# A change to a kernel

A Trainium2 kernel in Tile. Each change is traced through the code before it is run; then its result is given, and at the end why.

## The inputs

From the reference program:

~~~python
kernel_name = 'mk_macaron_d1_jaxref_r8_032874'
_drawn_inputs = setup_inputs
def setup_inputs(seed: int=0):
    np.random.seed(seed)
    _w = jnp.asarray
    def _L0_attn_setup():
        import jax, jax.numpy as jnp
        import numpy as np
        BATCH, SEQ, D_MODEL, N_HEADS, D_HEAD = (2, 256, 256, 16, 128)
        ATTN_SCALE = np.sqrt(D_HEAD).astype(np.float32)
        IGNORE = jnp.float32(-100000.0)
        key = jax.random.key(seed)
        ks = jax.random.split(key, 5)
        init = 1.0 / np.sqrt(D_MODEL)
        return {'x': jax.random.normal(ks[0], (BATCH, SEQ, D_MODEL), jnp.float32), 'W_Q': jax.random.normal(ks[1], (N_HEADS, D_MODEL, D_HEAD), jnp.float32) * init, 'W_K': jax.random.normal(ks[2], (N_HEADS, D_MODEL, D_HEAD), jnp.float32) * init, 'W_V': jax.random.normal(ks[3], (N_HEADS, D_MODEL, D_HEAD), jnp.float32) * init, 'W_O': jax.random.normal(ks[4], (N_HEADS, D_HEAD, D_MODEL), jnp.float32) * init, 'b_Q': jnp.zeros((N_HEADS, D_HEAD), jnp.float32), 'b_K': jnp.zeros((N_HEADS, D_HEAD), jnp.float32), 'b_V': jnp.zeros((N_HEADS, D_HEAD), jnp.float32), 'b_O': jnp.zeros((D_MODEL,), jnp.float32)}
    _L0_attn_in = _L0_attn_setup()
    def _L0_ffn_setup():
        import jax, jax.numpy as jnp
        import numpy as np
        H = 256
        E = 8
        TOP_K = 2
        I_MOE = 176
        I_SH = 704
        BS, NT = (2, 64)
        key = jax.random.key(seed)
        ks = jax.random.split(key, 7)
        s = lambda d: (1.0 / np.sqrt(d)).astype(np.float32)
        return {'hidden_states': jax.random.normal(ks[0], (BS, NT, H), jnp.float32), 'gate_w': jax.random.normal(ks[1], (E, H), jnp.float32) * s(H), 'w1': jax.random.normal(ks[2], (E, 2 * I_MOE, H), jnp.float32) * s(H), 'w2': jax.random.normal(ks[3], (E, H, I_MOE), jnp.float32) * s(I_MOE), 'shared_gate_up_w': jax.random.normal(ks[4], (2 * I_SH, H), jnp.float32) * s(H), 'shared_down_w': jax.random.normal(ks[5], (H, I_SH), jnp.float32) * s(I_SH), 'shared_gate_w': jax.random.normal(ks[6], (1, H), jnp.float32) * s(H)}
    _L0_ffn_in = _L0_ffn_setup()
    _d = {'L0_attn_x': _L0_attn_in['x'], 'L0_attn_W_Q': _L0_attn_in['W_Q'], 'L0_attn_W_K': _L0_attn_in['W_K'], 'L0_attn_W_V': _L0_attn_in['W_V'], 'L0_attn_W_O': _L0_attn_in['W_O'], 'L0_attn_b_Q': _L0_attn_in['b_Q'], 'L0_attn_b_K': _L0_attn_in['b_K'], 'L0_attn_b_V': _L0_attn_in['b_V'], 'L0_attn_b_O': _L0_attn_in['b_O'], 'L0_ffn_gate_w': _L0_ffn_in['gate_w'], 'L0_ffn_w1': _L0_ffn_in['w1'], 'L0_ffn_w2': _L0_ffn_in['w2'], 'L0_ffn_shared_gate_up_w': _L0_ffn_in['shared_gate_up_w'], 'L0_ffn_shared_down_w': _L0_ffn_in['shared_down_w'], 'L0_ffn_shared_gate_w': _L0_ffn_in['shared_gate_w']}
    _x0 = _d['L0_attn_x']
    _d['L0_attn_x'] = jax.random.normal(jax.random.fold_in(jax.random.key(seed), 1), (4, 256, 256), dtype=_x0.dtype)
    del _x0
    return _d
def setup_inputs(seed=0):
    import zlib
    import numpy as np
    out = dict(_drawn_inputs(seed))
    spreads = {'L0_attn_b_Q': (0.0, 0.1),
     'L0_attn_b_K': (0.0, 0.1),
     'L0_attn_b_V': (0.0, 0.1),
     'L0_attn_b_O': (0.0, 0.1)}
    factors = {}
    for name, (base, spread) in spreads.items():
        noise = np.random.default_rng([zlib.crc32(name.encode()), seed]).standard_normal(out[name].shape)
        drawn = base * np.exp(spread * noise) if base else spread * noise
        out[name] = jnp.asarray(drawn.astype(out[name].dtype))
    for name, factor in factors.items():
        out[name] = (out[name] * factor).astype(out[name].dtype)
    return out
~~~

## The kernel

This version passes the check below. Parts that the changes do not touch are left out, as marked.

~~~python
import math
from contextlib import ExitStack
import concourse.bass as bass
import concourse.tile as tile
from concourse import mybir
from concourse.masks import make_identity
from concourse._compat import with_exitstack
F32 = mybir.dt.float32
F32R = mybir.dt.float32r
BF16 = mybir.dt.bfloat16
I32 = mybir.dt.int32
AF = mybir.ActivationFunctionType
ALU = mybir.AluOpType
AX = mybir.AxisListType
P = 128
B, S, D = 4, 256, 256
H, DH = 16, 128
E, IM, ISH = 8, 176, 704
NT = B * S // P
TPB = 4
NB = NT // TPB
TB = TPB * P
DC = D // P
GU = 2 * IM
REST = IM - P
HALF = 64
NSC = ISH // P
# ... lines 28 to 39 stand in the diff
    ctx: ExitStack,
    tc: tile.TileContext,
    x,
    w_route,
    w_gu,
    w_down,
    w_sgu,
    w_sdown,
    w_heads,
# ... lines 49 to 52 left out
):
    nc = tc.nc
    const = ctx.enter_context(tc.tile_pool(name="const", bufs=1))
    work = ctx.enter_context(tc.tile_pool(name="work", bufs=2))
    small = ctx.enter_context(tc.tile_pool(name="small", bufs=1))
    psum = ctx.enter_context(tc.tile_pool(name="psum", bufs=2, space=bass.MemoryType.PSUM))
    dram = ctx.enter_context(tc.tile_pool(name="dram", bufs=1, space=bass.MemoryType.DRAM))
    def ps_a(name):
        return psum.tile([P, 512], F32, tag="a", name=name, bufs=4)
    def ps_b(name):
# ... lines 63 to 70 stand in the diff
        size = math.prod(shape)
        if dtype == BF16:
            size //= 2
        v = area[:, start : start + size]
        if dtype is not None:
            v = v.bitcast(dtype)
        if len(shape) == 2:
            v = v.rearrange("p (a b) -> p a b", b=shape[1])
        elif len(shape) == 3:
            v = v.rearrange("p (a b c) -> p a b c", b=shape[1], c=shape[2])
        return v
    W = DC * GH * DH
    m = {}
    def area(name, phase, size, dtype):
        return work.tile([P, size], dtype, tag=name, name=f"{name}_{phase}", bufs=1)
    def area_a(phase):
        t = area("area_a", phase, E * DC * GU, F32R)
# ... lines 88 to 95 left out
    def area_b(phase):
        t1 = area("area_b1", phase, 6 * TB, F32R)
        t2 = area("area_b2", phase, 5 * TB, F32 if phase == 2 else F32R)
        if phase != 2:
            m["hid"] = [carve((t1, t2)[i // 6], i % 6 * TB, [TB]) for i in range(11)]
            return
        m["wqk1"] = [[carve(t1, (q * 2 + i) * W, [DC, GH * DH]) for i in range(2)] for q in range(2)]
        m["z"].append([carve(t1, 4 * W + i * TB, [TB]) for i in range(2)])
        m["v"] = [carve(t2, 2 * b * TB, [TPB, GH * DH]) for b in range(2)]
        m["aT"] = [carve(t2, 4 * TB, [3 * P])]
    def area_c(phase):
        t1 = area("area_c1", phase, 2688, F32 if phase == 2 else F32R)
        t2 = area("area_c2", phase, 1536, F32)
        if phase == 2:
            m["q"] = [carve(t1, b * TB, [TB]) for b in range(2)]
            m["k"] = [carve(t1, (2 + b) * TB, [TB]) for b in range(2)]
            m["aT"].append(carve(t1, 4 * TB, [3 * P]))
            m["s"] = [carve(t2, b * 3 * P, [3, P]) for b in range(4)]
            return
# ... lines 115 to 122 stand in the diff
        m["at"] = carve(t2, 1024, [2, NT, E])
    xt = [keep(f"x{blk}", [P, TPB, D]) for blk in range(NB)]
    def load_x(blk, t0, t1):
        rows = slice((blk * TPB + t0) * P, (blk * TPB + t1) * P)
        nc.sync.dma_start(xt[blk][:, t0:t1, :], x[rows, :].rearrange("(t p) d -> p t d", p=P))
    cst = keep("cst", [P, sum(CONSTS.values())])
    part, at = {}, 0
    for name, size in CONSTS.items():
        part[name] = cst[:, at : at + size]
        at += size
    ident = part["ident"]
# ... lines 134 to 149 stand in the diff
    def router_weights():
        raw = staged("wr_raw", [P, DC, E + 1], w_route, nc.sync)
        split(raw, wr[0][:, :, : E + 1], wr[1][:, :, : E + 1])
    wsgu = [keep(f"wsgu{i}", [P, 11, DC, P], F32R) for i in range(2)]
    def sgu_weights(c):
        n = slice(c, min(c + 2, 11))
        raw = staged(f"sgu{c}", [P, n.stop - n.start, DC, P], w_sgu[:, n], nc.sync)
        split(raw, wsgu[0][:, n], wsgu[1][:, n])
    wsdown = [keep(f"wsdown{i}", [P, NSC + 1, D], F32R) for i in range(2)]
    def sdown_weights(c):
        n = slice(c, c + 2)
        raw = staged(f"sdown{c}", [P, 2, D], w_sdown[:, n], nc.sync)
        split(raw, wsdown[0][:, n], wsdown[1][:, n])
    one8 = keep("one8", [P, E])
    nc.gpsimd.memset(one8, 1.0)
    ones = keep("ones", [P, P], BF16)
    nc.gpsimd.memset(ones, 1.0)
    hid = [keep(f"hid{i}", [P, 2 * P]) for i in range(2)]
# ... lines 168 to 171 left out
    before = keep("before", [P, P], BF16)
    def gu_weights(n, e, lo_eng):
        raw = staged(f"w1_{n}_{e}", [P, DC * GU], w_gu[:, e, :], nc.sync)
        if n == 1:
            nc.scalar.copy(w1hi[:, e], raw)
        lo_eng.tensor_tensor(m["w1lo"][:, e], raw, w1hi[:, e], ALU.subtract)
    def down_weights(e, lo_eng):
        raw = staged(f"w2_{e}", [P, 2, D], w_down[e], nc.sync)
        split(raw, w2[0][:, e], w2[1][:, e], lo_eng)
    def passes(ps, ws, xs, start, stop):
        for i, (a, b) in enumerate(((0, 0), (0, 1), (1, 0))):
            nc.tensor.matmul(ps, ws[a], xs[b], start=start and i == 0, stop=stop and i == 2)
# ... lines 184 to 186 left out
    def stats(blk, n, tt):
        nm = f"{n}_{blk}"
        if tt == 0:
            mvs[blk] = small.tile([P, TPB, 2], F32, tag="mv", name=f"mv_{nm}", bufs=2)
        st = small.tile([P, 6], F32, tag="st", name=f"st_{nm}_{tt}", bufs=4)
        nc.vector.bn_stats(st, xt[blk][:, tt, :])
        return lambda: nc.vector.bn_aggr(mvs[blk][:, tt, :], st)
    def root(blk, n):
        rss[blk] = rs = small.tile([P, TPB], F32, tag="rs", name=f"rs_{n}_{blk}", bufs=2)
        nc.vector.tensor_scalar(rs, mvs[blk][:, :, 1], LN_EPS, None, ALU.add)
        nc.gpsimd.tensor_tensor(rs, rs, half, ALU.pow)
    def measure(blk, n):
        for f in [stats(blk, n, tt) for tt in range(TPB)]:
            f()
        root(blk, n)
    def norm(blk, n):
        xn[n, blk] = t = work.tile([P, TPB, D], F32, tag="xn", name=f"xn_{n}_{blk}", bufs=1)
        for tt in range(TPB):
            nc.vector.tensor_scalar(
                t[:, tt, :], xt[blk][:, tt, :], mvs[blk][:, tt, 0:1], rss[blk][:, tt : tt + 1],
                ALU.subtract, ALU.mult,
# ... lines 208 to 214 stand in the diff
        for dc in range(DC):
            for tt in range(TPB):
                nc.tensor.transpose(
                    pts[dc][:, tt * P : (tt + 1) * P], xn[n, blk][:, tt, dc * P : (dc + 1) * P], ident
                )
            nc.scalar.copy(xT[blk][0][:, dc, :], pts[dc])
            nc.vector.tensor_tensor(xT[blk][1][:, dc, :], pts[dc], xT[blk][0][:, dc, :], ALU.subtract)
    lg = {}
    lT = {}
    def stat(n, name, shape=(P, NT), dt=F32):
        return small.tile(list(shape), dt, tag=name, name=f"{name}_{n}")
    def logits(blk, n):
        pl = ps_b(f"pl_{n}_{blk}")
# ... lines 228 to 234 stand in the diff
        pt = ps_b(f"plt_{n}_{blk}")
        for tt in range(TPB):
            nc.tensor.transpose(
                pt[:, tt * 16 : tt * 16 + E + 1], lT[blk][: E + 1, tt * P : (tt + 1) * P],
                ident[: E + 1, : E + 1],
            )
        nc.vector.tensor_copy(
            lg[n][:, blk * TPB : (blk + 1) * TPB, :],
            pt[:, : TPB * 16].rearrange("p (t e) -> p t e", e=16)[:, :, : E + 1],
        )
    def route(n):
        lo = lg[n][:, :, :E]
        oh = stat(n, "oh", (P, 2, NT, E))
        gates = stat(n, "gates", (P, 3, NT))
        def spread(t):
            return t.unsqueeze(2).to_broadcast([P, NT, E])
        def first_max(src, k, oh_k):
            m = stat(n, f"m{k}")
            nc.vector.tensor_reduce(m, src, AX.X, ALU.max)
            eq = stat(n, "eq", (P, NT, E))
            nc.vector.tensor_tensor(eq, src, spread(m), ALU.is_equal)
            nc.vector.tensor_mul(eq, eq, rank)
            r = stat(n, "r")
            nc.vector.tensor_reduce(r, eq, AX.X, ALU.max)
# ... lines 259 to 264 stand in the diff
        both = stat(n, "both", (P, NT + 1, E), BF16)
        nc.vector.memset(both[:, NT, :], 0.0)
        nc.vector.tensor_tensor(both[:, :NT, :], oh[:, 0], oh[:, 1], ALU.add)
        nc.vector.tensor_sub(gates[:, 0, :], m1, m2)
        nc.vector.tensor_sub(gates[:, 1, :], m2, m1)
        nc.vector.tensor_copy(gates[:, 2, :], lg[n][:, :, E])
        nc.scalar.activation(gates, gates, AF.Tanh, scale=0.5)
        nc.vector.tensor_scalar(gates, gates, 0.25, 0.25, ALU.mult, ALU.add)
        yield gates, None, None
        pr = ps_b(f"pr_{n}")
        nc.tensor.matmul(
            pr[:, : (NT + 1) * E], before, both.rearrange("p t e -> p (t e)"), start=True, stop=False
        )
        for t in range(NT):
            nc.tensor.matmul(
                pr[:, (t + 1) * E : (NT + 1) * E].rearrange("p (t e) -> p t e", e=E),
                ones,
                both[:, t : t + 1, :].to_broadcast([P, NT - t, E]),
# ... lines 283 to 288 left out
        nc.vector.tensor_tensor(
            more, pr3[:, NT, :].unsqueeze(2).to_broadcast([P, E, NT]), thr, ALU.is_gt
        )
        nt_e = stat(n, "nt_e", (P, E))
        nc.vector.tensor_reduce(nt_e, more, AX.X, ALU.add)
        end = stat(n, "end", (P, E))
        nc.vector.tensor_tensor_scan(end, one8, nt_e, 0.0, ALU.mult, ALU.add)
        first = stat(n, "first", (P, E))
        nc.vector.tensor_sub(first, end, nt_e)
        nc.vector.scalar_tensor_tensor(
            rk, first.unsqueeze(1).to_broadcast([P, NT, E]), float(P), pr3[:, :NT, :],
            ALU.mult, ALU.add,
        )
        atk = m["at"]
        nc.vector.tensor_tensor(
            atk, oh, rk.unsqueeze(1).to_broadcast([P, 2, NT, E]), ALU.mult
        )
# ... lines 306 to 311 stand in the diff
        nc.vector.tensor_scalar(split_i[:, 1], slot_i, P - 1, None, ALU.bitwise_and)
# ... lines 313 to 321 stand in the diff
                place[:, ts].unsqueeze(2).to_broadcast([P, NT, P]),
                part["iota"].unsqueeze(1).to_broadcast([P, NT, P]),
                ALU.is_equal,
            )
        past = m["past"]
        nc.vector.tensor_tensor(
            past, parts[:, 0].unsqueeze(2).to_broadcast([P, 2 * NT, J]),
# ... lines 329 to 341 stand in the diff
            nc.tensor.matmul(
# ... lines 343 to 353 stand in the diff
            part["edge"][0:1].unsqueeze(2).to_broadcast([1, J, E]), ALU.is_le,
        )
        ex = stat(n, "ex", (1, J))
# ... lines 357 to 377 stand in the diff
        nc.scalar.copy(t[0], pt3)
        nc.vector.tensor_tensor(t[1], pt3, t[0], ALU.subtract)
    w1f = w1hi.rearrange("p e i -> p (e i)")
    w2f = [w.rearrange("p e c d -> p (e c d)") for w in w2]
    chosen = {}
    def expert_b(n, j, expert):
        if j % 4 == 0:
            n4 = min(4, SLOT_TILES - j)
            _, vals = nc.values_load_multi_w_load_instructions(
                expert[0:1, j : j + n4], engines=[mybir.EngineType.PE], min_val=0, max_val=E - 1,
                skip_runtime_bounds_check_because="a count of ones, cut at E - 1",
# ... lines 389 to 392 left out
        pg = ps_a(f"pg_{n}_{j}")
        for dc in range(DC):
# ... lines 395 to 403 left out
        nc.vector.tensor_mul(
            h[:, P:].rearrange("p (i r) -> p i r", i=2)[:, :, :REST],
            sl[:, P:].unsqueeze(1).to_broadcast([P, 2, REST]),
            pg[:, IM + P : GU].unsqueeze(1).to_broadcast([P, 2, REST]),
        )
    def expert_c(n, j):
        ph = ps_c(f"ph_{n}_{j}")
        for c in range(2):
            nc.tensor.transpose(
                ph[:, c * P : (c + 1) * P], hid[j % 2][:, c * P : (c + 1) * P], ident
            )
        t = m["hT"][j % 3]
        nc.scalar.copy(t.rearrange("p c t -> p (c t)"), ph[:, : 2 * P])
        nc.vector.tensor_tensor(m["hL"][j % 3], ph[:, :P], t[:, 0, :], ALU.subtract)
        nc.vector.tensor_tensor(t[HALF:, 1, :], ph[HALF:, P : 2 * P], t[HALF:, 1, :], ALU.subtract)
    def expert_d(n, j):
        e = chosen[j]
        py = ps_a(f"py_{n}_{j}")
        at = [bass.ds(e * (2 * D) + c * D, D) for c in range(2)]
        t = m["hT"][j % 3]
# ... lines 424 to 485 stand in the diff
        for i in range(2):
            nc.tensor.matmul(
                po[:, :D], m["hid"][0][:, cols], wsdown[i][:, NSC, :], start=i == 0, stop=False
            )
        for c in range(NSC):
            passes(
                po[:, :D], [t[:, cols] for t in m["hid"][2 * c + 1 : 2 * c + 3]],
                [w[:, c, :] for w in wsdown], False, c == NSC - 1,
            )
        xx = xt[blk][:, tt, :]
        t = blk * TPB + tt
        nc.vector.scalar_tensor_tensor(xx, po[:, :D], gates[:, 2, t : t + 1], xx, ALU.mult, ALU.add)
    bqkv = keep("bqkv", [P, 3, H])
    bq, bk, bv = (bqkv[:, i, :] for i in range(3))
    bo = keep("bo", [P, D])
    def biases():
        nc.sync.dma_start(bqkv, b_qkv)
        nc.sync.dma_start(bo, b_o.partition_broadcast(P))
# ... lines 504 to 512 stand in the diff
        h = g * GH + j
        w = m[f"wqk{g % 2}"]["qk".index(name)]
        pp = ps_a(f"p{name}_{blk}_{h}")
        for dc in range(DC):
            passes(
                pp, [t[:, dc, j * DH : (j + 1) * DH] for t in w], [t[:, dc, :] for t in xT[blk]],
                dc == 0, dc == DC - 1,
            )
        if name == "q":
            nc.scalar.activation(m["q"][i % 2], pp, AF.Identity, bias=bq[:, h : h + 1])
        else:
            nc.vector.tensor_scalar(m["k"][i % 2], pp, bk[:, h : h + 1], None, ALU.add)
    def values(i, b):
        g, blk, _ = units[i]
        pv = ps_a(f"pv_{blk}_{g}_{b}")
        for k in range(2):
            cols = slice((2 * b + k) * P, (2 * b + k + 1) * P)
# ... lines 530 to 538 left out
    def scores(i, b):
        o = b * S
        nm = f"{i}_{b}"
        q, k = m["q"][i % 2], m["k"][i % 2]
        ps = ps_b(f"ps_{nm}")
# ... lines 544 to 567 left out
    def turn_scores(i, b):
        pt = ps_c(f"pt_{i}_{b}")
# ... lines 570 to 577 left out
        g, blk, j = units[i]
# ... lines 579 to 590 left out
    def project_out(i, b):
        g, blk, _ = units[i]
# ... lines 593 to 600 left out
        xx = xt[blk][:, 2 * b : 2 * b + 2, :].rearrange("p t d -> p (t d)")
        nc.vector.tensor_add(xx, po, xx)
    def attention_step(i, extra=()):
        extra = dict(extra)
# ... lines 605 to 624 left out
                values(nxt, b)
        others(0)
        turn_scores(i, 0)
        turn_scores(i, 1)
        do(3)
        others(1)
        do(4)
        weigh(i)
# ... lines 633 to 660 stand in the diff
            "turn": lambda blk: turn(blk, n),
            "logits": lambda blk: logits(blk, n),
            "lturn": lambda blk: logits_turn(blk, n),
            "route": lambda _: routing(),
            "fetch": lambda _: first_fetches(),
            "a": lambda j: expert_a(n, j),
        }
        def planned(plan):
            return {
# ... lines 670 to 692 stand in the diff
        return plan
    def heads(g, *names):
        return [lambda n=n: load_head(g, n) for n in names]
    def splits(g, *names):
        return [lambda n=n: split_head(g, n) for n in names]
    for area_x in (area_a, area_b, area_c):
        area_x(1)
    load_x(0, 0, 2)
    load_x(0, 2, 4)
    measure(0, 1)
# ... lines 703 to 754 stand in the diff
    project(0, "k")
    values(0, 0)
    for tt in range(TPB):
        state1["come"](TPB + tt)
# ... lines 759 to 773 stand in the diff
                1: [(2, splits(g + 1, "k")), (5, heads(g + 1, "v"))],
                2: [(2, splits(g + 1, "v"))],
                3: [],
            }[r])
        if g > 0 and r == 0:
            also(extra, [(4, heads(g, "o"))])
        if g > 0 and r == 1:
            also(extra, [(1, splits(g, "o"))])
        if i == last:
            extra = {
# ... lines 784 to 830 stand in the diff
    from concourse.bass_utils import run_bass_kernel_spmd
    a = {n.removeprefix("L0_"): np.asarray(v) for n, v in inputs.items()}
    w1 = a["ffn_w1"].transpose(2, 0, 1)
    w1 = w1.reshape(DC, P, E, GU).transpose(1, 2, 0, 3)
    sgu = a["ffn_shared_gate_up_w"]
    g, u = sgu[:ISH], sgu[ISH:]
    n = NSC * P
    chunks = np.stack([g[:n].reshape(NSC, P, D), u[:n].reshape(NSC, P, D)], axis=1)
    sgu = np.concatenate([chunks.reshape(2 * n, D), g[n:], u[n:]], axis=0)
    sgu = sgu.reshape(2 * NSC + 1, P, DC, P).transpose(3, 0, 2, 1)
    route = np.concatenate([a["ffn_gate_w"], a["ffn_shared_gate_w"]], axis=0)
    w2 = a["ffn_w2"].transpose(0, 2, 1)
    rest = np.pad(w2[:, P:], ((0, 0), (0, HALF - REST), (0, 0)))
    down = np.stack([w2[:, :P], np.concatenate([rest, rest], axis=1)], axis=2)
    sdown = a["ffn_shared_down_w"].T
    sdown = np.concatenate([sdown, sdown[n:]], axis=0).reshape(NSC + 1, P, D).transpose(1, 0, 2)
    heads = [
# ... lines 848 to 851 left out
    heads = np.stack(heads, axis=1)
    arrays = {
        "x": a["attn_x"].reshape(B * S, D),
        "w_route": route.T.reshape(DC, P, E + 1).transpose(1, 0, 2),
        "w_gu": w1.reshape(P, E, DC * GU),
# ... lines 857 to 859 left out
        "w_heads": heads,
        "b_qkv": np.stack([a[f"attn_b_{n}"].T for n in "QKV"], axis=1),
        "b_o": a["attn_b_O"],
    }
    row = np.arange(P)
    consts = {
        "ident": np.eye(P),
        "before": row[:, None] < row[None, :],
        "iota": np.tile(row, (P, 1)),
        "mask": np.concatenate([NEG * (row[:, None] < row[None, :] - o) for o in (0, P, 0)], axis=1),
# ... lines 870 to 876 stand in the diff
    nc = bacc.Bacc("TRN2", target_bir_lowering=False, num_devices=1)
    args = [
        nc.dram_tensor(n, v.shape, mybir.dt.from_np(v.dtype), kind="ExternalInput").ap()
# ... lines 880 to 886 stand in the diff
~~~

## The check

Each version is built for the chip and then run in the instruction-level simulator with its race detector on. The run must end, and the outputs must be finite and agree with the reference within bounds. A version can fail by a data race, a semaphore race, a deadlock, NaN or inf, wrong values, a read of memory that it has not written, or a refusal by the build. The simulator fills memory that was never written with NaN and refuses most reads of bytes that still belong to an earlier tile. Tile gives a tile its slot at its first write; tiles of one tag take their slots in the order in which the code first writes them, while other ready work may be reordered; a deadlock over slots is found when the kernel is built.

## Change 1, to the kernel above

~~~diff
--- before.py
+++ after.py
@@ -28,12 +28,17 @@
 GH = 2
 NG = H // GH
 SLOT_TILES = 2 * NT + E - 1
+STEPS = 2 * (11 + TPB)
+SPAN = 2 * B * S
+XG = 6
+STAGES = 4
 NEG = -1.0e30
 LN_EPS = 1e-5
 SCALE = 1.0 / math.sqrt(DH)
 CONSTS = {
     "ident": P, "before": P, "iota": P, "mask": 3 * P, "rank": NT * E, "thr": E * NT,
-    "edge": SLOT_TILES, "tok": 2 * NT,
+    "edge": SLOT_TILES, "tok": 1 + 2 * NT,
+    "spare": SLOT_TILES,
 }
 @with_exitstack
 def tile_macaron(
@@ -63,8 +68,8 @@
         return psum.tile([P, 512], F32, tag="b", name=name)
     def ps_c(name):
         return psum.tile([P, 512], F32, tag="c", name=name)
-    normed = dram.tile([B * S, D], F32, name="normed")
-    results = dram.tile([SLOT_TILES * P, D], F32, name="results")
+    normed = dram.tile([B * S + 1, D], F32, name="normed")
+    results = dram.tile([1 + 2 * SPAN + SLOT_TILES * P, D], F32, name="results")
     def keep(name, shape, dtype=F32):
         return const.tile(list(shape), dtype, tag=name, name=name)
     def carve(area, start, shape, dtype=None):
@@ -115,8 +120,8 @@
         m["xgT"] = [[carve(t1, (b * 2 + i) * D, [DC, P]) for i in range(2)] for b in range(3)]
         m["hT"] = [carve(t1, 1536 + b * 384, [2, P]) for b in range(3)]
         m["hL"] = [carve(t1, 1536 + b * 384 + 256, [P]) for b in range(3)]
-        m["xg"] = [carve(t2, b * D, [D]) for b in range(4)]
-        m["y"] = [carve(t2, 1024 + b * D, [D]) for b in range(2)]
+        m["xg"] = [carve(t2, b * D, [D]) for b in range(XG)]
+        m["back"] = [carve(t2, b * 2 * D, [2, D]) for b in range(XG // 2)]
         J = SLOT_TILES
         m["past"] = carve(t2, 0, [2 * NT, J])
         m["here"] = carve(t2, 2 * NT * J, [2, 2 * NT, J], BF16)
@@ -134,16 +139,18 @@
     mask = part["mask"].rearrange("p (b k) -> p b k", k=P)
     rank = part["rank"].rearrange("p (t e) -> p t e", e=E)
     thr = part["thr"].rearrange("p (e j) -> p e j", e=E)
-    tok = part["tok"].rearrange("p (i t) -> p i t", i=2)
+    spare = part["spare"]
     def split(raw, hi, lo, lo_eng=None):
         nc.scalar.copy(hi, raw)
         (lo_eng or nc.vector).tensor_tensor(lo, raw, hi, ALU.subtract)
     def staged(name, shape, src, queue):
-        t = work.tile(shape, F32, tag="stage", name=name, bufs=3)
+        t = work.tile(shape, F32, tag="stage", name=name, bufs=STAGES)
         queue.dma_start(t, src)
         return t
     half = keep("half", [P, TPB])
     nc.gpsimd.memset(half, -0.5)
+    zero = keep("zero", [1, D])
+    nc.gpsimd.memset(zero, 0.0)
     wr = [keep(f"wr{i}", [P, DC, P], F32R) for i in range(2)]
     for i in range(2):
         nc.gpsimd.memset(wr[i].bitcast(F32), 0.0)
@@ -208,7 +215,7 @@
             )
         if n != 2:
             nc.sync.dma_start(
-                normed[blk * TB : (blk + 1) * TB, :].rearrange("(t p) d -> p t d", p=P), t
+                normed[1 + blk * TB : 1 + (blk + 1) * TB, :].rearrange("(t p) d -> p t d", p=P), t
             )
     def turn(blk, n):
         pts = [ps_b(f"lnp_{n}_{blk}_{dc}") for dc in range(DC)]
@@ -228,7 +235,7 @@
         for dc in range(DC):
             passes(pl, [w[:, dc, :] for w in wr], [t[:, dc, :] for t in xT[blk]], dc == 0, dc == DC - 1)
         lT[blk] = work.tile([P, TB], F32, tag="h", name=f"lT_{n}_{blk}")
-        nc.vector.tensor_copy(lT[blk][: E + 1, :], pl[: E + 1, :])
+        nc.scalar.copy(lT[blk][: E + 1, :], pl[: E + 1, :])
     def logits_turn(blk, n):
         if blk == 0:
             lg[n] = stat(n, "lg", (P, NT, E + 1))
@@ -259,6 +266,7 @@
             nc.vector.tensor_tensor(oh_k, eq, spread(r), ALU.is_equal)
             return m
         m1 = first_max(lo, 1, oh[:, 0])
+        yield gates, None, None
         rest = stat(n, "rest", (P, NT, E))
         nc.vector.scalar_tensor_tensor(rest, oh[:, 0], -3.0e38, lo, ALU.mult, ALU.add)
         m2 = first_max(rest, 2, oh[:, 1])
@@ -306,6 +314,7 @@
         slot_i = stat(n, "slot_i", (P, 2 * NT), I32)
         with nc.allow_low_precision("whole numbers below 4096"):
             nc.vector.tensor_reduce(slot_i, atk.rearrange("p k t e -> p (k t) e"), AX.X, ALU.add)
+        yield gates, None, None
         J = SLOT_TILES
         split_i = stat(n, "split_i", (P, 2, 2 * NT), I32)
         nc.vector.tensor_scalar(split_i[:, 0], slot_i, 7, None, ALU.logical_shift_right)
@@ -313,9 +322,10 @@
         parts = stat(n, "parts", (P, 2, 2 * NT))
         nc.vector.tensor_copy(parts, split_i)
         place = parts[:, 1]
-        yield gates, None, None
         lanes = work.tile([P, 2 * NT, P], BF16, tag="xn", name=f"lanes_{n}", bufs=1)
         for k in range(2):
+            if k:
+                yield gates, None, None
             ts = slice(k * NT, (k + 1) * NT)
             nc.vector.tensor_tensor(
                 lanes[:, ts, :],
@@ -329,13 +339,10 @@
             part["edge"].unsqueeze(1).to_broadcast([P, 2 * NT, J]), ALU.is_equal,
         )
         here = m["here"]
-        nc.vector.tensor_scalar(here[:, 0], past, tok[:, 0, 0:1], None, ALU.mult)
-        for k in range(2):
-            ts = slice(k * NT, (k + 1) * NT)
-            nc.vector.tensor_tensor(
-                here[:, 1, ts, :], past[:, ts], tok[:, 1, :].unsqueeze(2).to_broadcast([P, NT, J]),
-                ALU.mult,
-            )
+        nc.vector.tensor_scalar(here[:, 0], past, part["tok"][:, 0:1], None, ALU.mult)
+        nc.vector.tensor_tensor(
+            here[:, 1], past, part["tok"][:, 1:].unsqueeze(2).to_broadcast([P, 2 * NT, J]), ALU.mult
+        )
         yield gates, None, None
         pi = ps_b(f"pi_{n}")
         for t in range(2 * NT):
@@ -343,11 +350,20 @@
                 pi[:, : 2 * J].rearrange("p (i j) -> p i j", i=2),
                 lanes[:, t, :], here[:, :, t, :], start=t == 0, stop=t == 2 * NT - 1,
             )
-        token = stat(n, "token", (P, J), I32)
-        with nc.allow_low_precision("whole numbers below 1024"):
+        row = stat(n, "row", (P, J), I32)
+        with nc.allow_low_precision("whole numbers below 4096"):
             nc.vector.tensor_reduce(
-                token, pi[:, : 2 * J].rearrange("p (i j) -> p j i", i=2), AX.X, ALU.add
-            )
+                row, pi[:, : 2 * J].rearrange("p (i j) -> p j i", i=2), AX.X, ALU.add
+            )
+        source = stat(n, "source", (P, J), I32)
+        nc.vector.tensor_scalar(source, row, SPAN - 1, None, ALU.bitwise_and)
+        yield gates, None, source
+        rowf = stat(n, "rowf", (P, J))
+        nc.vector.tensor_copy(rowf, row)
+        alone = stat(n, "alone", (P, J))
+        nc.vector.scalar_tensor_tensor(alone, rowf, 0.0, spare, ALU.is_equal, ALU.mult)
+        target = stat(n, "target", (P, J), I32)
+        nc.vector.tensor_tensor(target, rowf, alone, ALU.add)
         done = stat(n, "done", (1, J, E))
         nc.vector.tensor_tensor(
             done, end[0:1].unsqueeze(1).to_broadcast([1, J, E]),
@@ -357,21 +373,21 @@
         nc.vector.tensor_reduce(ex, done, AX.X, ALU.add)
         expert = stat(n, "expert", (1, J), I32)
         nc.vector.tensor_scalar(expert, ex, float(E - 1), None, ALU.min)
-        yield gates, (expert, token), slot_i
-    def fetch(j, token):
+        yield gates, (expert, target), source
+    def fetch(j, source):
         nc.gpsimd.indirect_dma_start(
-            out=m["xg"][j % 4],
+            out=m["xg"][j % XG],
             out_offset=None,
             in_=normed[:, :],
-            in_offset=bass.IndirectOffsetOnAxis(ap=token[:, j : j + 1], axis=0),
-            bounds_check=B * S - 1,
+            in_offset=bass.IndirectOffsetOnAxis(ap=source[:, j : j + 1], axis=0),
+            bounds_check=B * S,
             oob_is_err=True,
         )
     def expert_a(n, j):
         pt = ps_b(f"pxg_{n}_{j}")
         for dc in range(DC):
             nc.tensor.transpose(
-                pt[:, dc * P : (dc + 1) * P], m["xg"][j % 4][:, dc * P : (dc + 1) * P], ident
+                pt[:, dc * P : (dc + 1) * P], m["xg"][j % XG][:, dc * P : (dc + 1) * P], ident
             )
         pt3 = pt[:, :D].rearrange("p (c t) -> p c t", c=DC)
         t = m["xgT"][j % 3]
@@ -424,62 +440,81 @@
         passes(py[:, :D], (t[:, 0, :], m["hL"][j % 3]), [w[:, at[0]] for w in w2f], True, False)
         for i in range(2):
             nc.tensor.matmul(py[:, :D], t[:, 1, :], w2f[i][:, at[1]], start=False, stop=i == 1)
-        nc.scalar.copy(m["y"][j % 2], py[:, :D])
-        nc.sync.dma_start(results[j * P : (j + 1) * P, :], m["y"][j % 2])
+        ys[j] = work.tile([P, D], F32, tag="stage", name=f"y_{n}_{j}", bufs=STAGES)
+        nc.scalar.copy(ys[j], py[:, :D])
+    ys = {}
+    sent = {}
+    def send(n, j, target):
+        sent[n, j] = s = nc.gpsimd.indirect_dma_start(
+            out=results[:, :],
+            out_offset=bass.IndirectOffsetOnAxis(ap=target[:, j : j + 1], axis=0),
+            in_=ys[j],
+            in_offset=None,
+            bounds_check=2 * SPAN + SLOT_TILES * P,
+            oob_is_err=True,
+        )
+        tc.declare_no_dep(s.ins, group=f"sent{n}", reason="the rows differ")
+        tc.add_to_no_dep_group(f"sent{n}", s.ins)
     back = {}
-    def fetch_back(t, n, slot):
-        for k in range(2):
-            if t < 2:
-                g = m["xg"][2 * t + k]
-            else:
-                g = work.tile([P, D], F32, tag="back", name=f"back_{n}_{t}_{k}", bufs=4)
-            back[t, k] = g
-            nc.gpsimd.indirect_dma_start(
-                out=g,
-                out_offset=None,
-                in_=results[:, :],
-                in_offset=bass.IndirectOffsetOnAxis(
-                    ap=slot[:, k * NT + t : k * NT + t + 1], axis=0
-                ),
-                bounds_check=SLOT_TILES * P - 1,
-                oob_is_err=True,
+    def fetch_back(t, n):
+        if t < XG // 2:
+            g = m["back"][t]
+        else:
+            g = work.tile([P, 2, D], F32, tag="stage", name=f"back_{n}_{t}", bufs=STAGES)
+        back[t] = g
+        rows = results[1 : 1 + 2 * SPAN, :].rearrange("(k r) d -> r k d", k=2)
+        load = nc.sync.dma_start(g, rows[t * P : (t + 1) * P])
+        for j in range(SLOT_TILES):
+            tc.add_manual_dep(
+                load.ins, sent[n, j].ins.name,
+                mybir.DependencyInfo(mybir.DependencyClass.Sync, mybir.DependencyReason.DATA),
+                reason="any tile may have a token's results",
             )
     def combine(t, gates):
         xx = xt[t // TPB][:, t % TPB, :]
         for k in range(2):
             nc.vector.scalar_tensor_tensor(
-                xx, back[t, k], gates[:, k, t : t + 1], xx, ALU.mult, ALU.add
-            )
+                xx, back[t][:, k, :], gates[:, k, t : t + 1], xx, ALU.mult, ALU.add
+            )
+    late = []
     def shared_up(blk, n):
         xs = xT[blk]
-        for i, c in enumerate((NSC, *range(NSC))):
-            nm = f"{n}_{blk}_{c}"
-            last = c == NSC
-            ps = []
-            for k in range(1 if last else 2):
-                p = ps_a(f"psh_{nm}_{k}")
-                for dc in range(DC):
-                    passes(
-                        p, [w[:, 2 * c + k, dc, :] for w in wsgu], [t[:, dc, :] for t in xs],
-                        dc == 0, dc == DC - 1,
-                    )
-                ps.append(p)
-                if k == 0 and not last:
-                    yield
-            h = work.tile([P, TB], F32, tag="h", name=f"h_{nm}")
-            hi = m["hid"][0 if last else 2 * c + 1]
-            if last:
-                up = slice(HALF, P)
-                nc.scalar.activation(h[up], ps[0][:HALF], AF.Silu)
-                nc.vector.tensor_mul(h[up], h[up], ps[0][up])
-                nc.vector.tensor_copy(hi[up], h[up])
-                nc.scalar.copy(hi[:HALF], hi[up])
-                nc.vector.tensor_tensor(hi[up], h[up], hi[up], ALU.subtract)
-            else:
-                nc.scalar.activation(h, ps[0], AF.Silu)
-                nc.vector.tensor_mul(h, h, ps[1])
-                split(h, hi, m["hid"][2 * c + 2])
+        def project_up(c, k):
+            p = ps_a(f"psh_{n}_{blk}_{c}_{k}")
+            for dc in range(DC):
+                passes(
+                    p, [w[:, 2 * c + k, dc, :] for w in wsgu], [t[:, dc, :] for t in xs],
+                    dc == 0, dc == DC - 1,
+                )
+            return p
+        def new_h(c):
+            return work.tile([P, TB], F32, tag="h", name=f"h_{n}_{blk}_{c}")
+        def finish_late():
+            while late:
+                late.pop()()
+        pg = project_up(NSC, 0)
+        yield
+        h, hi, up = new_h(NSC), m["hid"][0], slice(HALF, P)
+        nc.scalar.activation(h[up], pg[:HALF], AF.Silu)
+        nc.vector.tensor_mul(h[up], h[up], pg[up])
+        nc.vector.tensor_copy(hi[up], h[up])
+        nc.scalar.copy(hi[:HALF], hi[up])
+        late.append(lambda h=h, hi=hi: nc.vector.tensor_tensor(hi[up], h[up], hi[up], ALU.subtract))
+        for c in range(NSC):
+            pg = project_up(c, 0)
             yield
+            finish_late()
+            h = new_h(c)
+            nc.scalar.activation(h, pg, AF.Silu)
+            pu = project_up(c, 1)
+            yield
+            nc.vector.tensor_mul(h, h, pu)
+            hi, lo = m["hid"][2 * c + 1 : 2 * c + 3]
+            nc.scalar.copy(hi, h)
+            late.append(
+                lambda h=h, hi=hi, lo=lo: nc.vector.tensor_tensor(lo, h, hi, ALU.subtract)
+            )
+        finish_late()
     def shared_down(blk, n, tt, gates):
         cols = slice(tt * P, (tt + 1) * P)
         po = ps_c(f"pso_{n}_{blk}_{tt}")
@@ -504,9 +539,9 @@
     raws = {}
     def load_head(g, name):
         raws[name] = staged(f"w{name}_raw{g}", [P, 2, GH * DH], w_heads[g, "qkvo".index(name)], nc.sync)
-    def split_head(g, name):
+    def split_head(g, name, lo_eng=nc.gpsimd):
         w = {"q": m[f"wqk{g % 2}"][0], "k": m[f"wqk{g % 2}"][1], "v": m["wv"], "o": m["wo"]}[name]
-        split(raws[name], w[0], w[1], nc.gpsimd)
+        split(raws[name], w[0], w[1], lo_eng)
     units = [(g, blk, j) for g in range(NG) for blk in range(NB) for j in range(GH)]
     def project(i, name):
         g, blk, j = units[i]
@@ -633,28 +668,30 @@
         do(5)
     def add_bo(blk):
         nc.vector.tensor_add(xt[blk], xt[blk], bo.unsqueeze(1).to_broadcast([P, TPB, D]))
-    def up_then_down(blk, n, state):
-        yield from shared_up(blk, n)
-        for tt in range(TPB):
-            shared_down(blk, n, tt, state["gates"])
-            yield
+    def shared(n, state):
+        for blk in range(NB):
+            yield from shared_up(blk, n)
+            for tt in range(TPB):
+                shared_down(blk, n, tt, state["gates"])
+                yield
     def weave(main, steps, plan):
-        for i in range(steps):
-            if next(main, main) is main:
-                break
+        for i in steps:
+            next(main)
             for f in plan.get(i, ()):
                 f()
     def ffn(n, ahead, plan, tail_plan):
-        state = {}
+        state = state3 if n == 3 else {}
         def routing():
             if "steps" not in state:
                 state["steps"] = route(n)
-            state["gates"], tiles, state["slot"] = next(state["steps"])
+            state["gates"], tiles, source = next(state["steps"])
+            if source is not None:
+                state["source"] = source
             if tiles:
-                state["expert"], state["token"] = tiles
+                state["expert"], state["target"] = tiles
         def first_fetches():
-            for j in range(4):
-                fetch(j, state["token"])
+            for j in range(XG):
+                fetch(j, state["source"])
         act = {
             "measure": lambda blk: measure(blk, n),
             "norm": lambda blk: norm(blk, n),
@@ -670,23 +707,24 @@
                 k: [f if callable(f) else (lambda f=f: act[f[0]](f[1])) for f in fs]
                 for k, fs in plan.items()
             }
-        count = 11 + TPB
-        weave(up_then_down(0, n, state), count, planned(plan))
-        rest = up_then_down(1, n, state)
-        weave(rest, ahead, {k - count: v for k, v in planned(plan).items()})
+        main = shared(n, state)
+        weave(main, range(ahead), planned(plan))
         J = SLOT_TILES
-        for j in range(J + 2):
-            if j + 4 < J:
-                fetch(j + 4, state["token"])
+        for j in range(J + 3):
             if j < J:
                 expert_b(n, j, state["expert"])
             if 1 <= j <= J:
                 expert_c(n, j - 1)
             if j + 2 < J:
                 expert_a(n, j + 2)
-            if j >= 2:
+            if 2 <= j <= J + 1:
                 expert_d(n, j - 2)
-        weave(rest, count, tail_plan(state))
+            if j >= 3:
+                send(n, j - 3, state["target"])
+            if XG <= j + XG - 1 < J:
+                fetch(j + XG - 1, state["source"])
+        weave(main, range(STEPS - ahead), tail_plan(state))
+        next(main, None)
     def also(plan, more):
         for k, fs in more:
             plan.setdefault(k, []).extend(fs)
@@ -703,52 +741,62 @@
     nc.sync.dma_start(cst[:, :P], consts[:, :P])
     sgu_weights(10)
     router_weights()
-    norm(0, 1)
     sgu_weights(0)
     load_x(1, 0, 4)
     nc.sync.dma_start(cst[:, P:], consts[:, P:])
+    norm(0, 1)
     turn(0, 1)
+    measure(1, 1)
+    nc.sync.dma_start(normed[0:1, :], zero)
+    state1 = {}
+    state3 = {}
     def tail1(state):
-        gates, slot = state["gates"], state["slot"]
+        gates = state["gates"]
         def come(t):
             combine(t, gates)
             stats(t // TPB, 2, t % TPB)()
         state1.update(state, come=come)
         area_a(2)
-        for t in range(TPB):
-            fetch_back(t, 1, slot)
+        for n in "qkvo":
+            load_head(0, n)
+        for t in range(3):
+            fetch_back(t, 1)
+        def prepare(name, *ts):
+            split_head(0, name, nc.vector)
+            for t in ts:
+                fetch_back(t, 1)
         return {
-            0: heads(0, "q", "k", "v"),
-            1: splits(0, "q"),
-            2: splits(0, "k"),
-            3: [lambda: come(0), *splits(0, "v"), *heads(0, "o")],
-            5: [lambda: come(1)],
-            6: splits(0, "o"),
-            7: [lambda: come(2)],
-            8: [lambda: come(3), lambda: root(0, 2)],
-            9: [lambda: [fetch_back(TPB + t, 1, slot) for t in range(TPB)], lambda: norm(0, 2)],
-            10: [lambda: turn(0, 2)],
+            1: [lambda: prepare("q", 3)],
+            2: [lambda: prepare("k", 4)],
+            3: [lambda: prepare("v", 5)],
+            4: [lambda: prepare("o", 6)],
+            5: [lambda: come(0)],
+            6: [lambda: come(1), lambda: come(2)],
+            7: [
+                lambda: come(3), lambda: fetch_back(7, 1), lambda: root(0, 2), lambda: norm(0, 2),
+                lambda: turn(0, 2),
+            ],
         }
-    state1 = {}
     plan = {
-        0: [("measure", 1)],
-        1: [lambda: sgu_weights(2), ("norm", 1)],
-        2: [("turn", 1), ("logits", 0)],
+        0: [("norm", 1)],
+        1: [("turn", 1), lambda: sgu_weights(2)],
+        2: [("logits", 0)],
         3: [lambda: sgu_weights(4), ("lturn", 0)],
         4: [("logits", 1)],
-        5: [lambda: sgu_weights(6), ("lturn", 1)],
-        6: [("route", 0), lambda: nc.vector.tensor_copy(before, part["before"])],
-        7: [lambda: sgu_weights(8)],
-        8: [("route", 0), lambda: sdown_weights(4)],
-        9: [("route", 0), lambda: sdown_weights(0)],
-        10: [lambda: sdown_weights(2)],
+        5: [lambda: sgu_weights(6), ("lturn", 1), lambda: nc.vector.tensor_copy(before, part["before"])],
+        6: [("route", 0), lambda: sdown_weights(4)],
+        7: [("route", 0), lambda: sgu_weights(8)],
+        8: [("route", 0), lambda: sdown_weights(0)],
+        9: [("route", 0), lambda: sdown_weights(2)],
+        11: [("route", 0)],
         12: [("route", 0), ("fetch", 0), biases],
-        16: [("a", 0)],
-        17: [("a", 1)],
+        13: [("route", 0)],
+        20: [("a", 0)],
+        21: [("a", 1)],
     }
-    also(plan, [(3 + e, [lambda e=e: gu_weights(1, e, nc.gpsimd)]) for e in range(E)])
-    also(plan, [(8 + e, [lambda e=e: down_weights(e, nc.vector)]) for e in range(E)])
-    ffn(1, 3, plan, tail1)
+    also(plan, [(k, [lambda e=e: gu_weights(1, e, nc.gpsimd)]) for e, k in enumerate((2, 4, 10, 11, 12, 13, 14, 14))])
+    also(plan, [(k, [lambda e=e: down_weights(e, nc.gpsimd)]) for e, k in enumerate((11, 12, 13, 15, 16, 17, 18, 19))])
+    ffn(1, 22, plan, tail1)
     area_b(2)
     area_c(2)
     project(0, "q")
@@ -759,15 +807,13 @@
     root(1, 2)
     values(0, 1)
     last = len(units) - 1
-    attn_order = tc.manual_schedule(engines={mybir.EngineType.PE, mybir.EngineType.DVE, mybir.EngineType.Activation})
-    attn_order.__enter__()
     for i in range(last + 1):
         g, r = divmod(i, 4)
         extra = {}
         if i == 0:
-            extra = {1: [lambda: norm(1, 2)], 3: [lambda: turn(1, 2)], 5: [lambda: add_bo(0)]}
-        if i == 1:
-            extra = {5: [lambda: add_bo(1)]}
+            extra = {3: [lambda: norm(1, 2)], 5: [lambda: turn(1, 2)]}
+        if i in (3, 4):
+            extra = {5: [lambda: add_bo(i - 3)]}
         if g + 1 < NG:
             also(extra, {
                 0: [(2, heads(g + 1, "q", "k")), (5, splits(g + 1, "q"))],
@@ -784,47 +830,46 @@
                 2: [lambda: measure(0, 3)], 4: [lambda: norm(0, 3)], 5: [lambda: turn(0, 3)]
             }
         attention_step(i, extra)
-    attn_order.__exit__(None, None, None)
     for b in range(2):
         project_out(last - 1, b)
     for area_x in (area_a, area_b, area_c):
         area_x(3)
+    def write(t):
+        nc.sync.dma_start(out[t * P : (t + 1) * P, :], xt[t // TPB][:, t % TPB, :])
     def tail3(state):
-        gates, slot = state["gates"], state["slot"]
+        gates = state["gates"]
         def finish(t):
             combine(t, gates)
-            if t < TPB:
-                write(t)
-        for t in range(NT):
-            fetch_back(t, 3, slot)
+            write(t)
+        for t in range(7):
+            fetch_back(t, 3)
         return {
-            3: [lambda: finish(0)],
-            5: [lambda: finish(1)],
-            6: [lambda: finish(2)],
-            7: [lambda: finish(3)],
-            8: [lambda: finish(4), lambda: write(4)],
-            9: [lambda: finish(5), lambda: write(5)],
-            10: [lambda: finish(6), lambda: write(6)],
-            11: [lambda: finish(7), lambda: write(7)],
+            5: [lambda: finish(0)],
+            6: [lambda: finish(1), lambda: finish(2)],
+            7: [lambda: finish(3), lambda: fetch_back(7, 3)],
         }
-    def write(t):
-        nc.sync.dma_start(out[t * P : (t + 1) * P, :], xt[t // TPB][:, t % TPB, :])
     plan = {
         0: [("measure", 1)],
         1: [("logits", 0)],
-        2: [("norm", 1)],
-        3: [("lturn", 0)],
-        4: [("turn", 1)],
+        2: [("norm", 1), ("lturn", 0)],
+        3: [("turn", 1)],
         5: [("logits", 1)],
         6: [("lturn", 1)],
         7: [("route", 0)],
+        8: [("route", 0)],
         9: [("route", 0)],
         10: [("route", 0)],
-        13: [("route", 0), ("fetch", 0)],
-        15: [("a", 0), ("a", 1)],
+        11: [("route", 0)],
+        12: [("route", 0), ("fetch", 0)],
+        13: [("route", 0)],
+        19: [("a", 0)],
+        20: [("a", 1)],
     }
-    also(plan, [(3 + e, [lambda e=e: gu_weights(3, e, nc.gpsimd)]) for e in range(E)])
-    ffn(3, 3, plan, tail3)
+    also(plan, [(4 + e, [lambda e=e: gu_weights(3, e, nc.gpsimd)]) for e in range(E)])
+    ffn(3, 22, plan, tail3)
+    for t in range(TPB, NT):
+        combine(t, state3["gates"])
+        write(t)
 def kernel(**inputs):
     import numpy as np
     import concourse.bacc as bacc
@@ -870,7 +915,11 @@
         "rank": np.tile(E - np.arange(E), (P, NT)),
         "thr": np.tile(P * np.arange(NT), (P, E)),
         "edge": np.tile(np.arange(SLOT_TILES), (P, 1)),
-        "tok": np.concatenate([row[:, None].repeat(NT, axis=1), np.tile(P * np.arange(NT), (P, 1))], axis=1),
+        "tok": np.concatenate(
+            [1 + row[:, None], np.tile(np.concatenate([P * np.arange(NT), SPAN + P * np.arange(NT)]), (P, 1))],
+            axis=1,
+        ),
+        "spare": 1 + 2 * SPAN + row[:, None] + P * np.arange(SLOT_TILES),
     }
     arrays["consts"] = np.concatenate([consts[n] for n in CONSTS], axis=1).astype(np.float32)
     arrays = {f"in_{n}": np.ascontiguousarray(v) for n, v in arrays.items()}
@@ -880,7 +929,7 @@
         for n, v in arrays.items()
     ]
     out = nc.dram_tensor("out", (B * S, D), F32, kind="ExternalOutput").ap()
-    with tile.TileContext(nc) as tc:
+    with tile.TileContext(nc) as tc, tc.manual_schedule(engines={mybir.EngineType.PE, mybir.EngineType.DVE, mybir.EngineType.Activation}):
         tile_macaron(tc, *args, out)
     r = run_bass_kernel_spmd(nc, [arrays], core_ids=[0])
     return r.results[0]["out"].reshape(B, S, D)
~~~

### Trace

1. The hunks, in order.
- Constants: STEPS = 2*(11+4) = 30, SPAN = 2048, XG = 6, STAGES = 4; `tok` becomes 17 wide, `spare` is 23 wide.
- DRAM: `normed` has 1025 rows, `results` 1+4096+2944 = 7041.
- `area_c`: six `xg`, three `back` views, no `y`.
- `stage` gets 4 slots; `zero` is added; `normed` writes shift by one row.
- `logits` evacuates on ScalarE.
- `route` yields more often and makes `row`, `source`, `target`.
- `fetch` uses `source`; `expert_d` writes `ys[j]` in tag `stage`; `send` scatters; `fetch_back` is a plain load with manual dependencies.
- `shared_up` defers the low-part subtraction in `late`; the weave pauses after 22 steps.
- Plans, tails and `add_bo` positions change; the manual schedule covers the whole kernel.

2. Row numbers. `here[:, 0]` carries 1+p, at most 128, and `here[:, 1]` carries 128t or 2048+128t, at most 2944 = 23*128. Each fits bf16's eight significant bits. A filled slot gets row = 1 + token + 2048k, at most 3072. `SPAN - 1` = 2047, so k=0 gives 1+token and k=1 gives (2049+token)&2047 = 1+token. `normed` stores token r at row 1+r. An empty slot gives 0, which is the row written by `nc.sync.dma_start(normed[0:1, :], zero)`. The bound `B * S` = 1024 is the last row.

3. Scatter targets. For row 0, `alone` is `spare` = 4097+p+128j, at most 4097+127+2816 = 7040, equal to the bound 2*2048+2944. For a real row `alone` is 0. Every target is unique: (token, k) pairs are distinct, and spare rows differ in p and j. The read `results[1 : 1 + 2 * SPAN]` with k=2 takes rows 1+2048k+128t+p, exactly the targets for t=0..7. Unwritten rows (tokens 1024..2047 of each half) are never read.

4. Does `route` yield the right number of times? The yields are: after m1, after tanh, after slot_i, inside `lanes` at k=1, after `here`, after `source`, final: seven. The old version prints four, matching its four calls, so no hidden one exists. Plan 1 calls at 6,7,8,9,11,12,13; the sixth, at 12, gives `source`, and `fetch` follows it. Plan 3 calls at 7..13 with `fetch` again at 12. `target` arrives at 13, before the expert loop. `shared_down` first needs gates at step 11, after tanh. `before` is copied at 5 and used at 8.

5. Overlaps in `area_c2` (1536 floats). `xg` takes 6*256 = 1536. `past` takes 0..367, `here` 368..735, `at` 1024..1151. The fetches at step 12 follow the `pi` matmuls and `atk`'s reduce, and the seventh segment reads only `end`, `edge`, `spare` and small tiles. `back` is written after the last `expert_a`. These are accesses of one tile, so its dependencies order them.

6. Expert loop, J=23. At j=1 the fetch is tile 6 into `xg[0]`, and `expert_a(0)` has been emitted. At j=10 it is tile 15 into `xg[3]`, whose tile 9 was turned at j=7. At j=17 it is tile 22. `expert_d` runs for j=2..24 and `send` for j=3..25, so `ys[0..22]` each exist before sending. A `y` slot returns after its send; four slots leave no loop.

7. Shared generator: each block yields 1+5*2+4 = 15 times, 30 in all. Steps 0..21 end after block 1's `pu` for c=2. `late` is empty there, but one `a` bank and one `h` slot stay held through the experts. Can that deadlock, with DVE order manual? Slots come from a free pool, leaving three `a` banks; `pg` and `py` are each consumed without needing the held one. What `sl` uses is left out; one `h` slot remains. The tail runs 8 more steps, then `next(main, None)`.

8. Tag `h` (2 slots) with `lT`. Plan 1 step 2 holds h0 and lT0; step 3 turns lT0; step 4's `finish_late` frees h0 before `new_h(1)`. Step 4 holds h1 and lT1. In plan 3 step 1 holds h_NSC in `late` and lT0; step 2 starts with `finish_late` before `new_h(0)`. Step 5 is alike. No cycle appears.

9. Tag `stage` in the tails. Tail 1 loads q,k,v,o into four slots; backs 3,4,5,6 follow their splits; back 7 follows `come(3)`, which frees back 3. Backs 4..7 are consumed before the attention loop's head loads. Tail 3 holds backs 3..6, then 7 after `finish(3)`. Backs 0..2 lie in `area_c2` and need no slot.

10. Weights before use. `project_up` takes chunks 2,3 at steps 3,4, after plan 1's load; 4,5 at 5,6 after plan 3; 6,7 at 7,8 after plan 5; 8,9 at 9,10 after plan 7. Down chunks land in plans 6, 8, 9, before step 11. The eight `gu` and eight `down` entries end at 14 and 19. GpSimd reads and writes SBUF in `split`, which is legal.

11. Do unordered sends race? `declare_no_dep` removes edges between sends only; the targets in step 3 are disjoint. The Trainium skill's DMA page warns that duplicate indices in one scatter lose data and that queue order is not completion order. Neither bites: indices are unique, and each load gets `add_manual_dep` against all 23 sends with class Sync. Sends of n=3 follow the n=1 loads through `combine` and the attention data. Whether the detector treats indirect writes by their actual rows cannot be seen.

12. Late lambdas bind h, hi and lo by default arguments. `add_bo(i - 3)` runs inside the same iteration, after both phase-2 norms. `turn(1, 2)` at unit 0 position 5 precedes unit 1, whose work prepares unit 2, the first of block 1. `lanes` (tag `xn`) is written at step 9, after both turns of xn. PSUM `b` is filled by at most two tiles in `turn`, each evacuated there.

13. Space: stage +2816 bytes, old `back` tag -4096, `zero` +1024, constants +96, four more small tiles +384: about +224 bytes per partition. The full total cannot be formed.

14. Weighing. No certain fault was found. The riskiest access is the plain load of `results` beside unordered scatters, closed by `tc.add_manual_dep(load.ins, sent[n, j].ins.name, ...)` for every j and by unique targets. The remaining doubt is the detector's view of those scatters and slot pressure under whole-kernel manual order. The forecast is a pass.

Verdict before the run: it passes the check (chance of passing: 72 in 100).

### Result

The version passed the check.

## Why change 1 passed

A near version deadlocked:

~~~text
DeadlockException: Deadlock detected!
Tile back_1_7_1565 (needed by I-1566, InstDMACopy from kernel.py::466) is waiting for a slot of tag 'stage' of pool 'work' (bufs=4); all of that tag's slots are held by back_1_3_1557, back_1_4_1559, back_1_5_1561, back_1_6_1563.
If the tiles on a line above must be live at the same time, raise bufs= for their tag or give some of them another tag.
  line 925, in kernel: with tile.TileContext(nc) as tc, tc.manual_schedule(engines={mybir.EngineType.PE, mybir.EngineType.DVE, mybir.EngineType.Activation}):
~~~

From that version to this one:

~~~diff
--- before.py
+++ after.py
@@ -758,16 +758,23 @@
         state1.update(state, come=come)
         area_a(2)
-        for t in range(NT):
-            fetch_back(t, 1)
         for n in "qkvo":
             load_head(0, n)
+        for t in range(3):
+            fetch_back(t, 1)
+        def prepare(name, *ts):
+            split_head(0, name, nc.vector)
+            for t in ts:
+                fetch_back(t, 1)
         return {
-            1: [lambda: split_head(0, "q", nc.vector)],
-            2: [lambda: split_head(0, "k", nc.vector)],
-            3: [lambda: split_head(0, "v", nc.vector)],
-            4: [lambda: split_head(0, "o", nc.vector)],
+            1: [lambda: prepare("q", 3)],
+            2: [lambda: prepare("k", 4)],
+            3: [lambda: prepare("v", 5)],
+            4: [lambda: prepare("o", 6)],
             5: [lambda: come(0)],
             6: [lambda: come(1), lambda: come(2)],
-            7: [lambda: come(3), lambda: root(0, 2), lambda: norm(0, 2), lambda: turn(0, 2)],
+            7: [
+                lambda: come(3), lambda: fetch_back(7, 1), lambda: root(0, 2), lambda: norm(0, 2),
+                lambda: turn(0, 2),
+            ],
         }
     plan = {
@@ -835,10 +842,10 @@
             combine(t, gates)
             write(t)
-        for t in range(NT):
+        for t in range(7):
             fetch_back(t, 3)
         return {
             5: [lambda: finish(0)],
             6: [lambda: finish(1), lambda: finish(2)],
-            7: [lambda: finish(3)],
+            7: [lambda: finish(3), lambda: fetch_back(7, 3)],
         }
     plan = {
~~~

The place most easily broken was tag `stage`, four slots, in `tail1`. The near version ran `for t in range(NT)` over `fetch_back(t, 1)` before any `load_head`. Tiles 0 to 2 go to `m["back"]`; tiles 3 to 7 are five tiles for four slots. The message agrees: `back_1_7_1565` waits while `back_1_3` to `back_1_6` hold all four.

Of the holders, the first released is back 3, by `come(3)` at step 7. That combine runs on VectorE, whose order is manual, and behind the four VectorE splits of steps 1 to 4. Those splits read the raw head tiles, whose first writes come after back 7 in the tag's order. So back 7 waits for `come(3)`, which waits for the splits, which wait for raws queued behind back 7. The message prints only the slot wait; the rest of the ring is read from the code. The rules are the tag's first-write order and the manual schedule.

The passing version loads q, k, v, o first. `prepare` puts one back tile behind each split, so tiles 3 to 6 take the freed slots. `lambda: fetch_back(7, 1)` stands after `come(3)`, which needs nothing queued behind it.

The trace in hindsight. The forecast was right. Step 9 decided it: it followed the four slots through loads, splits and "back 7 follows `come(3)`, which frees back 3", the point on which the near version deadlocked. Recounted: seven yields and seven calls in each plan, 30 generator steps with 22 before the experts, largest target 7040, growth 224 bytes. Step 7 leaned on left-out lines for `sl`, and step 11 left the detector's view of the scatters open. The pass settles that neither caused a deadlock or a reported race; chip behaviour was not run.

To carry over. When prefetches share a slot tag with staging loads under a manual engine order, list the tag's first writes in code order and check that each release needed by the next tile does not sit behind an instruction whose own input is queued later in that tag.
